# A change to a kernel

A Trainium2 kernel in raw Bass. Each change is traced through the code before it is run; then its result is given, and at the end why.

## The inputs

From the reference program:

~~~python
kernel_name = 'mk_vit_tower_postln_d1_tok_img1024_r4_32d1c8'
~~~

The reference program's inputs, by name, type and shape:

~~~text
x: float32 [16, 3, 96, 96]
L0_tok_ln1_w: float32 [768]
L0_tok_W: float32 [256, 768]
L0_tok_ln2_w: float32 [256]
L0_attn_Wq: float32 [2048, 256]
L0_attn_Wk: float32 [2048, 256]
L0_attn_Wv: float32 [2048, 256]
L0_attn_Wo: float32 [256, 2048]
L0_attn_lambda_q1: float32 [8, 128]
L0_attn_lambda_k1: float32 [8, 128]
L0_attn_lambda_q2: float32 [8, 128]
L0_attn_lambda_k2: float32 [8, 128]
L0_attn_rms_scale: float32 [256]
L0_ffn_Wg: float32 [256, 8]
L0_ffn_W1: float32 [8, 256, 352]
L0_ffn_W2: float32 [8, 256, 352]
L0_ffn_W3: float32 [8, 352, 256]
L0_ffn_Ws1: float32 [256, 704]
L0_ffn_Ws2: float32 [256, 704]
L0_ffn_Ws3: float32 [704, 256]
~~~

## The kernel

This version passes the check below. Parts that the changes do not touch are left out, as marked.

~~~python
from contextlib import ExitStack
import concourse.bass as bass
from concourse import mybir
F32 = mybir.dt.float32
F32R = mybir.dt.float32r
U32 = mybir.dt.uint32
ACT = mybir.ActivationFunctionType
ALU = mybir.AluOpType
AX_X = mybir.AxisListType.X
P = 128
IMAGES = 16
IMG_TOK = 36
TOK = IMAGES * IMG_TOK
TILES = 5
TROWS = [min(P, TOK - P * t) for t in range(TILES)]
D = 256
DC = D // P
PATCH = 768
KC = PATCH // P
HEADS = 8
# ... lines 21 to 27 stand in the diff
SHARED0 = 64
CHUNKS = 28
SHARED_CHUNKS = 6
EPS = 1e-5
LAMBDA_INIT = 0.8 - 0.6 * 0.7408182206817179
SCALE = 1.0 / 128 ** 0.5
OUT_C = 1.0 - LAMBDA_INIT
def build(nc, x, tokw, consts, pe_tab, g2, wqk, wv, wo, ident_d, masks, wg, s12, s3, w12, w3, out):
    ctx = ExitStack()
    with ctx:
        def sb(name, shape, dt=F32):
            return ctx.enter_context(nc.sbuf_tensor(name, shape, dt))
        def sem(name):
            return ctx.enter_context(nc.semaphore(name))
        region = sb("region", [P, TILES * PATCH])
        xr = region[:, :].rearrange("p (t f) -> p t f", t=TILES)
        xg_raw = region[0:GRP, 0:2 * GRPS * D].rearrange("p (g d) -> p g d", d=D)
        gates = region[:, 0:4 * TOK].rearrange("p (s n) -> p s n", s=4)
        split_region = sb("split_region", [P, 2 * KC * TOK], F32R)
        xT = [split_region[:, i * KC * TOK:(i + 1) * KC * TOK].rearrange("p (k n) -> p k n", k=KC) for i in range(2)]
        h2T = [split_region[:, i * DC * TOK:(i + 1) * DC * TOK].rearrange("p (k n) -> p k n", k=DC) for i in range(2)]
        base12 = 2 * DC * TOK
# ... lines 50 to 59 left out
        ident = sb("ident", [P, P])
        ones = sb("ones", [P, P])
        pet = sb("pet", [P, TILES, D])
        g2b = sb("g2b", [P, D])
        mask_raw = sb("mask_raw", [2, GRP + HALF])
        mask = sb("mask", [2, GRP + HALF], F32R)
# ... lines 66 to 71 left out
        hT = [sb(f"hT{i}", [P, DC, TOK], F32R) for i in range(2)]
# ... lines 73 to 76 left out
        qk_raw = sb("qk_raw", [P, 2, 4 * D])
        v_raw = sb("v_raw", [P, 2, 2 * D])
        o_raw = sb("o_raw", [P, 2, 2 * D])
        qks = [sb(f"qks{i}", [P, 2, 4 * D], F32R) for i in range(2)]
        vs = [sb(f"vs{i}", [P, 2, 2 * D], F32R) for i in range(2)]
        os_ = [sb(f"os{i}", [P, 2, 2 * D], F32R) for i in range(2)]
        qkT = [sb(f"qkT{i}", [P, 4, HALF], F32R) for i in range(2)]
        prob = sb("prob", [GRP, 2 * GRPS, GRP])
        smax = sb("smax", [GRP, 2 * GRPS])
        ssum = sb("ssum", [GRP, 2 * GRPS])
        rsum = sb("rsum", [GRP, 2 * GRPS])
        attn = sb("attn", [GRP, GRPS, GRP])
        aT = [sb(f"aT{i}", [GRP, HALF], F32R) for i in range(2)]
        axT = [sb(f"axT{i}", [P, DC, HALF], F32R) for i in range(2)]
        oT = [sb(f"oT{i}", [P, 2, DC, TOK], F32R) for i in range(2)]
        sq = sb("sq", [P, DC, HALF])
        sqs = sb("sqs", [P, 2, TOK])
        ms = sb("ms", [P, TILES])
        rinv = sb("rinv", [P, TILES])
        wgr = sb("wgr", [P, DC, EXPERTS])
        wgs = [sb(f"wgs{i}", [P, DC, EXPERTS], F32R) for i in range(2)]
        logit = sb("logit", [P, TILES, EXPERTS])
        top = sb("top", [P, TILES, 8])
        topi = sb("topi", [P, TILES, 8], U32)
        topf = sb("topf", [P, TILES, 2])
        iota = sb("iota", [P, EXPERTS])
# ... lines 103 to 108 stand in the diff
        sil = ffn_rows[:, 0:TOK].rearrange("p (s n) -> p s n", s=2)
        hraw = ffn_rows[:, TOK:2 * TOK].rearrange("p (s n) -> p s n", s=2)
        hh = [a[:, :, :].rearrange("p k d -> p (k d)")[:, 0:TOK].rearrange("p (s n) -> p s n", s=2) for a in tws]
        yT = tw[:, :, :].rearrange("p k d -> p (k d)")[:, 0:DC * TOK].rearrange("p (k n) -> p k n", k=DC)
        ax = tw[:, :, :].rearrange("p k d -> p (k d)")[0:GRP, 0:GRPS * D].rearrange("p (g d) -> p g d", g=GRPS)
        ps = ctx.enter_context(nc.psum_tensor("ps", [P, 8, 512], F32))
        h_dram = nc.dram_tensor("h_scratch", (TOK, D), F32, kind="Internal").ap()
        g_dram = nc.dram_tensor("gate_scratch", (EXPERTS * 11, TOK), F32, kind="Internal").ap()
        ld_const = sem("ld_const")
        ld_mask = sem("ld_mask")
        ld_tw = sem("ld_tw")
        h_stored = sem("h_stored")
        ld_xg = sem("ld_xg")
        g_stored = sem("g_stored")
        out_stored = sem("out_stored")
        mem_ready = sem("mem_ready")
        stat1 = sem("stat1")
        rstd1 = sem("rstd1")
        rstd2 = sem("rstd2")
        rstd3 = sem("rstd3")
# ... lines 129 to 138 left out
        stat2 = sem("stat2")
# ... lines 140 to 175 left out
        pe_o = sem("pe_o")
        act_hi = sem("act_hi")
        act_o = sem("act_o")
        dve_o = sem("dve_o")
        pool_sq = sem("pool_sq")
        pe_stat = sem("pe_stat")
        dve_stat = sem("dve_stat")
        pool_rinv = sem("pool_rinv")
        pe_f = sem("pe_f")
        dve_f = sem("dve_f")
        hi_qk = sem("hi_qk")
        lo_qk = sem("lo_qk")
        hi_v = sem("hi_v")
        lo_v = sem("lo_v")
        hi_o = sem("hi_o")
        lo_o = sem("lo_o")
        stat3 = sem("stat3")
        h2_ready = sem("h2_ready")
        pe_h2t = sem("pe_h2t")
# ... lines 195 to 200 stand in the diff
        pe_gt = sem("pe_gt")
        gt_ready = sem("gt_ready")
        hi_12 = sem("hi_12")
        lo_12 = sem("lo_12")
        hi_3 = sem("hi_3")
        lo_3 = sem("lo_3")
        pe_up = sem("pe_up")
        act_sil = sem("act_sil")
        pool_gate = sem("pool_gate")
        dve_h = sem("dve_h")
        act_h = sem("act_h")
        dve_hl = sem("dve_hl")
        pe_dn = sem("pe_dn")
        y_ready = sem("y_ready")
        pe_yt = sem("pe_yt")
        y_tok = sem("y_tok")
        stat4 = sem("stat4")
        y_done = sem("y_done")
        iota_ready = sem("iota_ready")
        ld_x = [sem(f"ld_x{t}") for t in range(TILES)]
        ld_qk = [sem(f"ld_qk{i}") for i in range(2)]
# ... lines 222 to 227 left out
        def tcols(t):
            return slice(P * t, P * t + TROWS[t])
# ... lines 230 to 232 left out
        def _(sp):
            for t in range(TILES):
                sp.dma_start(xr[0:TROWS[t], t, :], x[P * t:P * t + TROWS[t], :]).then_inc(ld_x[t], 16)
                if t == 0:
                    sp.dma_start(ident[:], ident_d).then_inc(ld_ident, 16)
                    sp.dma_start(cst[:], consts).then_inc(ld_tw, 16)
                    sp.dma_start(tw[:], tokw).then_inc(ld_tw, 16)
            sp.dma_start(qk_raw[:, 0, :], wqk[0, :, :]).then_inc(ld_qk[0], 16)
            sp.dma_start(g2b[:], g2.broadcast_to([P, D])).then_inc(ld_const, 16)
            sp.dma_start(pet[:, 0:4, :], pe_tab[0:512, :].rearrange("(t p) d -> p t d", p=P)).then_inc(ld_const, 16)
            sp.dma_start(pet[0:64, 4, :], pe_tab[512:TOK, :]).then_inc(ld_const, 16)
            sp.dma_start(wgr[:], wg).then_inc(ld_const, 16)
            sp.dma_start(mask_raw[:], masks).then_inc(ld_mask, 16)
            sp.dma_start(qk_raw[:, 1, :], wqk[1, :, :]).then_inc(ld_qk[1], 16)
# ... lines 247 to 249 left out
            for t in range(TILES):
                sp.wait_ge(h_ready, t + 1)
                sp.dma_start(h_dram[P * t:P * t + TROWS[t], :], h[0:TROWS[t], t, :]).then_inc(h_stored, 16)
# ... lines 253 to 258 left out
            def head_pair(i):
                for r in range(2):
                    hd = 2 + 2 * i + r
                    sp.wait_ge(lo_qk, 2 * i + r + 1)
                    sp.dma_start(qk_raw[:, r, :], wqk[bass.ds(hd, 1), :, :].rearrange("a p n -> p (a n)")).then_inc(ld_qk[r], 16)
# ... lines 264 to 269 left out
            def load_gate(i, r):
                for b in range(4):
                    sp.dma_start(gates[32 * b:32 * b + 32, r, :],
                                 g_dram[bass.ds(4 * i + b, 1), :].broadcast_to([32, TOK])).then_inc(ld_g[r], 16)
# ... lines 274 to 281 left out
            sp.dma_start(g_dram.rearrange("(e k) n -> e k n", k=11),
                         gateT[:, :].unsqueeze(1).broadcast_to([EXPERTS, 11, TOK])).then_inc(g_stored, 16)
            load_w(5, 1)
            sp.wait_ge(g_stored, 16)
            for r in range(4):
                load_gate(r, r)
            for c in range(6, 10):
                load_w(c, c % 2)
            def gate_rest(c, r4):
                sp.wait_ge(pool_gate, 2 * (c - 4 - SHARED_CHUNKS) + 2)
                load_gate(c - SHARED_CHUNKS, r4)
                load_w(c, r4 % 2)
            with sp.Fori(0, 4) as i:
                for r in range(4):
                    gate_rest(10 + 4 * i + r, r)
            for r in range(2):
                gate_rest(26 + r, r)
            for t in range(TILES):
                sp.wait_ge(y_done, t + 1)
                sp.dma_start(out[P * t:P * t + TROWS[t], :], h[0:TROWS[t], t, :]).then_inc(out_stored, 16)
            sp.wait_ge(out_stored, 16 * TILES)
        def mm3(o, lhs, rhs, first, last):
            nc.tensor.matmul(o, lhs[0], rhs[0], start=first, stop=False)
            nc.tensor.matmul(o, lhs[0], rhs[1], start=False, stop=False)
# ... lines 306 to 314 stand in the diff
                pe.wait_ge(xn_ready, t + 1)
                if t >= 2:
                    pe.wait_ge(dve_t, 2 * (t - 1))
                for k in range(KC):
                    l = nc.tensor.transpose(ps[:, 2 * (t % 2) + k // 3, P * (k % 3):P * (k % 3) + n],
                                            xr[0:n, t, P * k:P * k + P], ident[0:n, 0:n])
                    if k % 3 == 2:
                        l.then_inc(pe_t, 1)
            def token_product(t):
                n = TROWS[t]
                pe.wait_ge(dve_t, 2 * (t + 1))
                if t == 0:
                    pe.wait_ge(tw_lo, KC)
                if t >= 3:
                    pe.wait_ge(h_part, t - 2)
                for k in range(KC):
                    l = mm3(ps[0:n, 4 + t % 3, 0:D], [a[:, k, tcols(t)] for a in xT], [a[:, k, :] for a in tws],
                            k == 0, k == KC - 1)
                l.then_inc(pe_z, 1)
            def h_transposes(t):
                n = TROWS[t]
                pe.wait_ge(h_ready, t + 1)
                if t >= 1:
                    pe.wait_ge(dve_ht, t)
                for k in range(DC):
                    l = nc.tensor.transpose(ps[:, 7, P * k:P * k + n], h[0:n, t, P * k:P * k + P], ident[0:n, 0:n])
                l.then_inc(pe_ht, 1)
            def lambda_sums():
                pe.wait_ge(mem_ready, 1)
                pe.wait_ge(lam_prod, 1)
# ... lines 345 to 350 stand in the diff
            token_product(1)
            patch_transposes(3)
            token_product(2)
            patch_transposes(4)
            pe.wait_ge(lam_exp, 1)
            h_transposes(0)
            token_product(3)
            h_transposes(1)
            token_product(4)
            h_transposes(2)
            def project(u, it, j):
                hd, hs, bank = u // 2, (u // 2) % 2, j
                if j == 0:
                    pe.wait_ge(lo_qk, hd + 1 + 2 * it)
                    if u <= 1:
                        pe.wait_ge(dve_ht, 3 if u == 0 else TILES)
                if u >= 3:
                    if j < 2:
                        pe.wait_ge(dve_ax, 2 * (u - 3) + j + 1 + 8 * it)
                    else:
                        pe.wait_ge(dve_o, 2 * (u - 3) + j - 1 + 8 * it)
                c0 = (j % 2) * 2 * D + (j // 2) * P
                cols = slice(HALF * (u % 2), HALF * (u % 2) + HALF)
                for k in range(DC):
                    l = mm3(ps[:, bank, 0:HALF], [a[:, hs, c0 + k * D:c0 + k * D + P] for a in qks],
                            [a[:, k, cols] for a in hT], k == 0, k == DC - 1)
                l.then_inc(pe_q, 1)
            def scores(u, it):
# ... lines 379 to 383 left out
                for j in range(2):
                    nc.tensor.matmul(ps[0:GRP, 4 + j, 0:HALF], mask[:, 0:GRP], mask[:, GRP:GRP + HALF], start=True, stop=False)
                    for g in range(GRPS):
                        c = slice(GRP * g, GRP * g + GRP)
                        l = mm3(ps[0:GRP, 4 + j, c], [a[:, 2 * j, c] for a in qkT], [a[:, 2 * j + 1, c] for a in qkT],
                                False, g == GRPS - 1)
                l.then_inc(pe_s, 1)
            def attn_transpose(s, it):
# ... lines 392 to 398 left out
                for g in range(GRPS):
                    l = nc.tensor.transpose(ps[0:GRP, 6, GRP * g:GRP * g + GRP], attn[:, g, :], ident[0:GRP, 0:GRP])
                l.then_inc(pe_pt, 1)
            def attend(u, it):
# ... lines 403 to 405 left out
                for b in range(2):
# ... lines 407 to 410 left out
                    for g in (2 * b, 2 * b + 1):
                        l = mm3(ps[0:GRP, b, D * (g % 2):D * (g % 2) + D], [a[:, GRP * g:GRP * g + GRP] for a in aT],
                                [a[:, GRPS * (u % 2) + g, :] for a in xg], True, True)
                    l.then_inc(pe_av, 1)
            def ax_transposes(u, it):
                pe.wait_ge(act_av, 2 * u + 2 + 8 * it)
                for k in range(DC):
                    for g in range(GRPS):
                        l = nc.tensor.transpose(ps[:, k, GRP * g:GRP * g + GRP], ax[:, g, P * k:P * k + P],
                                                ident[0:GRP, 0:GRP])
                    l.then_inc(pe_ax, 1)
            def values(u, it):
# ... lines 423 to 426 left out
                for e in range(DC):
# ... lines 428 to 431 left out
                    for k in range(DC):
                        l = mm3(ps[:, 2 + e, 0:HALF], [a[:, hs, k * D + P * e:k * D + P * e + P] for a in vs],
                                [a[:, k, :] for a in axT], k == 0, k == DC - 1)
                    l.then_inc(pe_o, 1)
            def sum_squares(hd, t, bank):
                return nc.tensor.matmul(ps[0:TROWS[t], bank, t:t + 1], sqs[:, hd % 2, tcols(t)], ones[:, 0:1],
# ... lines 438 to 445 left out
            def output_tile(hd, t, bank):
                for k in range(DC):
                    l = mm3(ps[0:TROWS[t], bank, 0:D], [a[:, hd % 2, k, tcols(t)] for a in oT],
                            [a[:, hd % 2, k * D:k * D + D] for a in os_], k == 0, k == DC - 1)
                l.then_inc(pe_f, 1)
            def output_tiles(hd, it, tiles):
                for t in tiles:
# ... lines 453 to 457 left out
                    elif t == 1:
                        pe.wait_ge(dve_stat, hd + 1 + 2 * it)
# ... lines 460 to 477 left out
                    square_sums((s - 3) // 2, it)
                if 1 <= s <= UNITS:
                    attend(s - 1, it)
                if s >= 3:
                    if s % 2 == 1:
                        output_tiles((s - 3) // 2, it, (0, 1, 2))
                    else:
                        output_tiles((s - 4) // 2, it, (3, 4))
                if 1 <= s <= UNITS:
                    ax_transposes(s - 1, it)
                if s + 1 < UNITS:
                    scores(s + 1, it)
                if 1 <= s <= UNITS:
                    values(s - 1, it)
            for s in range(0, 4):
                step(s)
            with pe.Fori(0, 2) as i:
                for r in range(4):
                    step(4 + r, i)
# ... lines 497 to 502 stand in the diff
            attend(14, 0)
            output_tiles(6, 0, (2, 3))
            ax_transposes(14, 0)
            output_tiles(6, 0, (4,))
# ... lines 507 to 512 stand in the diff
                l = sum_squares(7, t, 5)
            l.then_inc(pe_stat, 1)
            pe.wait_ge(lo_o, HEADS)
            pe.wait_ge(dve_o, 30)
# ... lines 517 to 522 stand in the diff
                pe.wait_ge(h2_ready, t + 1)
                for k in range(DC):
# ... lines 525 to 530 stand in the diff
            pe.wait_ge(dve_stat, HEADS)
            for t in range(2, TILES):
                l = sum_squares(7, t, 5)
            l.then_inc(pe_stat, 1)
            pe.wait_ge(dve_o, 2 * UNITS)
            pe.wait_ge(dve_f, 36)
            output_tile(7, 2, 6)
# ... lines 538 to 543 stand in the diff
                c, cs, m = v // 2, (v // 2) % 2, up_rows(v // 2)
                cols = slice(HALF * (v % 2), HALF * (v % 2) + HALF)
                if v <= 1:
                    pe.wait_ge(dve_h2t, 3 + 2 * v)
                if v % 2 == 0:
                    pe.wait_ge(lo_12, c + 1 + 2 * it)
                if v >= 2:
                    pe.wait_ge(act_sil, v - 1 + 4 * it)
                for i in range(2):
                    if v >= 2 and i == 1:
                        pe.wait_ge(dve_h, v - 1 + 4 * it)
                    for k in range(DC):
                        l = mm3(ps[0:m, 2 * (v % 2) + i, 0:HALF], [a[:, cs, i, k, 0:m] for a in w12s],
                                [a[:, k, cols] for a in h2T], k == 0, k == DC - 1)
                    l.then_inc(pe_up, 1)
            def down(v, it=0):
                c, cs, m = v // 2, (v // 2) % 2, up_rows(v // 2)
                if v % 2 == 0:
                    pe.wait_ge(lo_3, c + 1 + 2 * it)
                pe.wait_ge(dve_hl, v + 1 + 4 * it)
                for k in range(DC):
                    l = mm3(ps[:, 4 + 2 * (v % 2) + k, 0:HALF], [a[0:m, cs, P * k:P * k + P] for a in w3s],
                            [a[0:m, v % 2, :] for a in hh], c == 0, c == CHUNKS - 1)
                l.then_inc(pe_dn, 1)
# ... lines 568 to 579 stand in the diff
            down(1)
# ... lines 581 to 587 stand in the diff
            for t in range(TILES):
# ... lines 589 to 594 stand in the diff
                    up(6 + r, i)
                    down(4 + r, i)
            for v in range(52, 56):
                if v + 2 < 2 * CHUNKS:
                    up(v + 2)
                down(v)
            for t in range(TILES):
                n = TROWS[t]
                pe.wait_ge(y_ready, 4)
                if t >= 4:
                    pe.wait_ge(y_tok, t - 3)
                for k in range(DC):
                    l = nc.tensor.transpose(ps[0:n, t % 4, P * k:P * k + P], yT[:, k, tcols(t)], ident[:, :])
                l.then_inc(pe_yt, 1)
        @block.scalar
        def _(act):
            def copy(o, i, scale=1.0):
                return nc.scalar.activation(o, i, ACT.Copy, scale=scale)
            def patch_apply(t):
                n = TROWS[t]
                act.wait_ge(nmr_ready, t + 1)
                nc.scalar.activation(xr[0:n, t, :], xr[0:n, t, :], ACT.Identity, bias=nmr[0:n, t:t + 1],
                                     scale=rstd[0:n, t:t + 1]).then_inc(xn_ready, 1)
            def patches_hi(t):
                n = TROWS[t]
                for b in range(2):
                    act.wait_ge(pe_t, 2 * t + b + 1)
                    copy(xT[0][:, 3 * b:3 * b + 3, tcols(t)],
                         ps[:, 2 * (t % 2) + b, 0:384].rearrange("p (k n) -> p k n", k=3)[:, :, 0:n]).then_inc(act_t, 1)
            def h_hi(t):
                n = TROWS[t]
                act.wait_ge(pe_ht, t + 1)
                copy(hT[0][:, :, tcols(t)],
                     ps[:, 7, 0:D].rearrange("p (k n) -> p k n", k=DC)[:, :, 0:n]).then_inc(act_ht, 1)
            patch_apply(0)
            act.wait_ge(ld_tw, 32)
            for k in range(KC):
                copy(tws[0][:, k, :], tw[:, k, :], gam1[:, k:k + 1]).then_inc(tw_hi, 1)
            patches_hi(0)
            patch_apply(1)
            act.wait_ge(pe_lam, 1)
# ... lines 636 to 648 stand in the diff
            def proj_hi(u, it, j):
                act.wait_ge(pe_q, 4 * u + j + 1 + 16 * it)
                copy(qkT[0][:, j, :], ps[:, j, 0:HALF]).then_inc(act_q, 1)
            def step(s, it=0):
                if s + 1 < UNITS:
                    proj_hi(s + 1, it, 0)
                    proj_hi(s + 1, it, 1)
                if 1 <= s <= UNITS:
                    act.wait_ge(pe_pt, s + 4 * it)
                    copy(aT[0][:], ps[0:GRP, 6, 0:HALF]).then_inc(act_pt, 1)
                if s + 1 < UNITS:
                    proj_hi(s + 1, it, 2)
                    proj_hi(s + 1, it, 3)
                if 0 <= s < UNITS:
                    act.wait_ge(dve_sub, s + 1 + 4 * it)
                    nc.scalar.activation(prob[:], prob[:], ACT.Exp, scale=SCALE).then_inc(act_exp, 1)
                if 1 <= s <= UNITS:
                    u = s - 1
                    for b in range(2):
# ... lines 668 to 670 left out
                        copy(ax[:, 2 * b:2 * b + 2, :], ps[0:GRP, b, 0:2 * D].rearrange("p (g d) -> p g d", g=2)).then_inc(act_av, 1)
                if s % 2 == 1 and (s + 3) // 2 < HEADS:
# ... lines 673 to 675 left out
                    act.wait_ge(ld_qk[hd % 2], 16 * (hd // 2 + 1 + it))
                    copy(qks[0][:, hd % 2, :], qk_raw[:, hd % 2, :]).then_inc(hi_qk, 1)
                if s % 2 == 0 and s < UNITS:
# ... lines 679 to 682 left out
                    copy(vs[0][:, hd % 2, :], v_raw[:, hd % 2, :]).then_inc(hi_v, 1)
                if 1 <= s <= UNITS:
                    for k in range(DC):
                        act.wait_ge(pe_ax, 2 * u + k + 1 + 8 * it)
                        copy(axT[0][:, k, :], ps[:, k, 0:HALF]).then_inc(act_ax, 1)
                    for e in range(DC):
                        act.wait_ge(pe_o, 2 * u + e + 1 + 8 * it)
                        copy(oT[0][:, (u // 2) % 2, e, HALF * (u % 2):HALF * (u % 2) + HALF], ps[:, 2 + e, 0:HALF],
# ... lines 691 to 693 left out
                        nc.scalar.activation(sq[:, e, :], ps[:, 2 + e, 0:HALF], ACT.Square).then_inc(act_o, 1)
                if s % 2 == 0 and s < UNITS:
# ... lines 696 to 698 left out
                    copy(os_[0][:, hd % 2, :], o_raw[:, hd % 2, :]).then_inc(hi_o, 1)
# ... lines 700 to 703 left out
            act.wait_ge(ld_qk[1], 16)
            copy(qks[0][:, 1, :], qk_raw[:, 1, :]).then_inc(hi_qk, 1)
            step(0)
            act.wait_ge(ld_xg, 16)
            for i in range(2):
                copy(xg[0][:, GRPS * i:GRPS * i + GRPS, :], xg_raw[:, GRPS * i:GRPS * i + GRPS, :]).then_inc(xg_hi, 1)
# ... lines 710 to 716 left out
            for t in range(TILES):
                n = TROWS[t]
                act.wait_ge(pe_h2t, t + 1)
                copy(h2T[0][:, :, tcols(t)],
                     ps[:, t, 0:D].rearrange("p (k n) -> p k n", k=DC)[:, :, 0:n]).then_inc(act_h2t, 1)
            def silu(v, it=0):
# ... lines 723 to 726 left out
                nc.scalar.activation(sil[0:m, v % 2, :], ps[0:m, 2 * (v % 2), 0:HALF], ACT.Silu).then_inc(act_sil, 1)
            def hidden_hi(v, it=0):
# ... lines 729 to 732 left out
                copy(hh[0][0:m, v % 2, :], hraw[0:m, v % 2, :]).then_inc(act_h, 1)
# ... lines 734 to 744 left out
            for k in range(DC):
                copy(yT[:, k, HALF:TOK], ps[:, 6 + k, 0:HALF]).then_inc(y_ready, 1)
        @block.vector
        def _(dve):
            V = nc.vector
            V.memset(mhalf[:], -0.5)
            V.memset(ones[:], 1.0)
# ... lines 752 to 759 left out
            def tok_weights_lo():
                for k in range(KC):
                    dve.wait_ge(tw_hi, k + 1)
                    V.scalar_tensor_tensor(tws[1][:, k, :], tw[:, k, :], gam1[:, k:k + 1], tws[0][:, k, :].bitcast(F32),
                                           ALU.mult, ALU.subtract).then_inc(tw_lo, 1)
            def patch_norm(t):
                n = TROWS[t]
# ... lines 767 to 772 left out
            def patches_lo(t):
                n = TROWS[t]
                for b in range(2):
                    dve.wait_ge(act_t, 2 * t + b + 1)
                    c = slice(3 * b, 3 * b + 3)
                    V.tensor_tensor(xT[1][:, c, tcols(t)],
                                    ps[:, 2 * (t % 2) + b, 0:384].rearrange("p (k n) -> p k n", k=3)[:, :, 0:n],
                                    xT[0][:, c, tcols(t)].bitcast(F32), ALU.subtract).then_inc(dve_t, 1)
            def token_stats(t):
                n = TROWS[t]
                dve.wait_ge(pe_z, t + 1)
                V.bn_stats(bns[0:n, t, 0, :], ps[0:n, 4 + t % 3, 0:D]).then_inc(stat2, 1)
                dve.wait_ge(stat2, 2 * t + 1)
                dve.wait_ge(xn_ready, t + 1)
                V.bn_aggr(mv[0:n, t, :], bns[0:n, t, 0, :]).then_inc(stat2, 1)
            def token_norm(t):
                n = TROWS[t]
                if t == 0:
                    dve.wait_ge(ld_const, 16 * 4)
                dve.wait_ge(stat2, 2 * t + 2)
                V.scalar_tensor_tensor(h[0:n, t, :], ps[0:n, 4 + t % 3, 0:D], mv[0:n, t, 0:1], g2b[0:n, :],
                                       ALU.subtract, ALU.mult).then_inc(h_part, 1)
                dve.wait_ge(h_part, t + 1)
                dve.wait_ge(rstd2, t + 1)
                V.scalar_tensor_tensor(h[0:n, t, :], h[0:n, t, :], rstd[0:n, t:t + 1], pet[0:n, t, :],
                                       ALU.mult, ALU.add).then_inc(h_ready, 1)
            def h_lo(t):
                n = TROWS[t]
                dve.wait_ge(act_ht, t + 1)
                V.tensor_tensor(hT[1][:, :, tcols(t)],
                                ps[:, 7, 0:D].rearrange("p (k n) -> p k n", k=DC)[:, :, 0:n],
                                hT[0][:, :, tcols(t)].bitcast(F32), ALU.subtract).then_inc(dve_ht, 1)
# ... lines 805 to 828 left out
            V.tensor_tensor(nlam[:], lexp[:, HEADS:2 * HEADS], lexp[:, 0:HEADS], ALU.subtract).then_inc(lam_part, 1)
# ... lines 830 to 833 left out
            s_view = ps[0:GRP, 4:6, 0:HALF].rearrange("p j (g n) -> p j g n", g=GRPS)
# ... lines 835 to 841 left out
            def subtract_max(u, it):
# ... lines 843 to 845 left out
                for j in range(2):
                    l = V.tensor_tensor(p_view[:, j, :, :], s_view[:, j, :, :],
                                        stats_view(smax)[:, j, :].unsqueeze(2).broadcast_to([GRP, GRPS, GRP]), ALU.subtract)
# ... lines 849 to 859 left out
            def proj_lo(u, it, j):
                dve.wait_ge(act_q, 4 * u + j + 1 + 16 * it)
                V.tensor_tensor(qkT[1][:, j, :], ps[:, j, 0:HALF], qkT[0][:, j, :].bitcast(F32),
                                ALU.subtract).then_inc(dve_q, 1)
            def add_tile(t, bank):
                n = TROWS[t]
                V.scalar_tensor_tensor(h[0:n, t, :], ps[0:n, bank, 0:D], rinv[0:n, t:t + 1], h[0:n, t, :],
# ... lines 867 to 875 left out
            def attn_lo(u, it):
                dve.wait_ge(act_pt, u + 1 + 4 * it)
                V.tensor_tensor(aT[1][:], ps[0:GRP, 6, 0:HALF], aT[0][:].bitcast(F32), ALU.subtract).then_inc(dve_pt, 1)
            def mean_squares(rows, cols, bank):
                c = 1.0 / (OUT_C * OUT_C)
                return V.tensor_scalar(ms[0:rows, cols], ps[0:rows, bank, cols], c / D, EPS * c, ALU.mult, ALU.add)
            def ax_lo(u, it):
                for k in range(DC):
                    dve.wait_ge(act_ax, 2 * u + k + 1 + 8 * it)
                    V.tensor_tensor(axT[1][:, k, :], ps[:, k, 0:HALF], axT[0][:, k, :].bitcast(F32),
                                    ALU.subtract).then_inc(dve_ax, 1)
            def o_lo(u, it):
                cols = slice(HALF * (u % 2), HALF * (u % 2) + HALF)
                for e in range(DC):
                    dve.wait_ge(act_o, 2 * u + e + 1 + 8 * it)
                    V.scalar_tensor_tensor(oT[1][:, (u // 2) % 2, e, cols], ps[:, 2 + e, 0:HALF], rms[:, e:e + 1],
                                           oT[0][:, (u // 2) % 2, e, cols].bitcast(F32),
                                           ALU.mult, ALU.subtract).then_inc(dve_o, 1)
            def step(s, it=0):
# ... lines 895 to 904 left out
                if s % 2 == 1 and s >= 3:
# ... lines 906 to 910 left out
                    mean_squares(64, slice(4, 5), 7).then_inc(dve_stat, 1)
# ... lines 912 to 941 left out
            V.tensor_copy(wgs[0][:], wgr[:]).then_inc(wg_split, 1)
            dve.wait_ge(wg_split, 1)
            V.tensor_tensor(wgs[1][:], wgr[:], wgs[0][:].bitcast(F32), ALU.subtract).then_inc(wg_split, 1)
            row_max(0, 0)
            step(0)
            def groups_lo(i):
                g = slice(GRPS * i, GRPS * i + GRPS)
                dve.wait_ge(xg_hi, i + 1)
                V.tensor_tensor(xg[1][:, g, :], xg_raw[:, g, :], xg[0][:, g, :].bitcast(F32), ALU.subtract).then_inc(xg_lo, 1)
# ... lines 951 to 970 left out
            def split3_lo(c, it=0):
                m = up_rows(c)
                dve.wait_ge(hi_3, c + 1 + 2 * it)
                V.tensor_tensor(w3s[1][0:m, c % 2, :], r3[0:m, c % 2, :], w3s[0][0:m, c % 2, :].bitcast(F32),
                                ALU.subtract).then_inc(lo_3, 1)
            def norm_stats(t, done):
                n = TROWS[t]
# ... lines 978 to 980 left out
            def normalise(t):
                n = TROWS[t]
                dve.wait_ge(rstd3, t + 1)
                V.tensor_scalar(h[0:n, t, :], h[0:n, t, :], mv[0:n, t, 0:1], rstd[0:n, t:t + 1],
                                ALU.subtract, ALU.mult).then_inc(h2_ready, 1)
            def h2_lo(t):
                n = TROWS[t]
                dve.wait_ge(act_h2t, t + 1)
                V.tensor_tensor(h2T[1][:, :, tcols(t)],
                                ps[:, t, 0:D].rearrange("p (k n) -> p k n", k=DC)[:, :, 0:n],
                                h2T[0][:, :, tcols(t)].bitcast(F32), ALU.subtract).then_inc(dve_h2t, 1)
# ... lines 992 to 1003 left out
            mean_squares(64, slice(4, 5), 7).then_inc(dve_stat, 1)
# ... lines 1005 to 1014 left out
            mean_squares(P, slice(0, 2), 5).then_inc(dve_stat, 1)
# ... lines 1016 to 1020 left out
            ax_lo(15, 0)
            for t in range(2):
                dve.wait_ge(dve_f, 36 + t)
                norm_stats(t, stat3)
            o_lo(15, 0)
            for t in range(2):
                normalise(t)
            dve.wait_ge(pe_stat, 9)
            mean_squares(P, slice(2, 4), 5)
            mean_squares(64, slice(4, 5), 5).then_inc(dve_stat, 1)
            for t in range(2):
                h2_lo(t)
            dve.wait_ge(pool_rinv, 9)
            for t in range(2, TILES):
                dve.wait_ge(pe_f, 36 + t)
                add_tile(t, (6, 7, 4)[t - 2])
                dve.wait_ge(dve_f, 36 + t)
                norm_stats(t, stat3)
            for t in range(2, TILES):
                normalise(t)
# ... lines 1041 to 1047 stand in the diff
                dve.wait_ge(dve_small, 1)
                for t in range(TILES):
                    l = V.max(top[:, t, :], logit[:, t, :])
                l.then_inc(dve_small, 1)
                dve.wait_ge(dve_small, 2)
                V.tensor_tensor(prb[:, :, 0:1], top[:, :, 1:2], top[:, :, 0:1], ALU.subtract).then_inc(dve_small, 1)
                for t in range(TILES):
                    l = V.max_index(topi[:, t, :], top[:, t, :], logit[:, t, :])
                l.then_inc(dve_small, 1)
                dve.wait_ge(dve_small, 4)
                V.tensor_copy(topf[:], topi[:, :, 0:2]).then_inc(dve_small, 1)
                dve.wait_ge(act_small, 1)
                V.tensor_scalar(prb[:, :, 2:3], prb[:, :, 1:2], 1.0, None, ALU.add).then_inc(dve_small, 1)
                dve.wait_ge(dve_small, 6)
                V.reciprocal(prb[:, :, 2:3], prb[:, :, 2:3]).then_inc(dve_small, 1)
                dve.wait_ge(dve_small, 7)
                V.tensor_tensor(prb[:, :, 3:4], prb[:, :, 1:2], prb[:, :, 2:3], ALU.mult).then_inc(dve_small, 1)
                dve.wait_ge(dve_small, 8)
                for t in range(TILES):
# ... lines 1067 to 1072 left out
            def hidden(v, it=0):
# ... lines 1074 to 1076 left out
                else:
                    dve.wait_ge(pool_gate, v - 2 * SHARED_CHUNKS + 1 + 4 * it)
                dve.wait_ge(pe_up, 2 * v + 2 + 8 * it)
                if v >= 2:
                    dve.wait_ge(act_h, v - 1 + 4 * it)
                    dve.wait_ge(dve_hl, v - 1 + 4 * it)
                V.tensor_tensor(hraw[0:m, v % 2, :], ps[0:m, 2 * (v % 2) + 1, 0:HALF], sil[0:m, v % 2, :],
                                ALU.mult).then_inc(dve_h, 1)
            def hidden_lo(v, it=0):
                m = up_rows(v // 2)
                dve.wait_ge(act_h, v + 1 + 4 * it)
                V.tensor_tensor(hh[1][0:m, v % 2, :], hraw[0:m, v % 2, :], hh[0][0:m, v % 2, :].bitcast(F32),
                                ALU.subtract).then_inc(dve_hl, 1)
            def ffn_step(v, it=0):
                if v % 2 == 1 and v // 2 + 2 < CHUNKS:
                    split12_hi(v // 2 + 2, it)
                hidden(v, it)
                if v % 2 == 1 and v // 2 + 1 < CHUNKS:
                    split3_hi(v // 2 + 1, it)
# ... lines 1096 to 1101 stand in the diff
            for v in range(2, 5):
                ffn_step(v)
            dve.wait_ge(pe_gt, 1)
            V.tensor_copy(gateT[:, 0:384], ps[0:EXPERTS, 0, 0:384])
            V.tensor_copy(gateT[:, 384:TOK], ps[0:EXPERTS, 1, 0:192]).then_inc(gt_ready, 1)
            for v in range(5, 2 * SHARED_CHUNKS):
                ffn_step(v)
            with dve.Fori(0, 10) as i:
                for r in range(4):
                    ffn_step(2 * SHARED_CHUNKS + r, i)
            for v in range(52, 56):
                ffn_step(v)
            dve.wait_ge(pe_dn, 2 * CHUNKS)
            for k in range(DC):
                V.tensor_copy(yT[:, k, 0:HALF], ps[:, 4 + k, 0:HALF]).then_inc(y_ready, 1)
            for t in range(TILES):
                n = TROWS[t]
                dve.wait_ge(pe_yt, t + 1)
                V.tensor_tensor(h[0:n, t, :], ps[0:n, t % 4, 0:D], h[0:n, t, :], ALU.add).then_inc(y_tok, 1)
                dve.wait_ge(y_tok, t + 1)
                norm_stats(t, stat4)
            for t in range(TILES):
                n = TROWS[t]
                dve.wait_ge(rstd4, t + 1)
                V.tensor_scalar(h[0:n, t, :], h[0:n, t, :], mv[0:n, t, 0:1], rstd[0:n, t:t + 1],
                                ALU.subtract, ALU.mult).then_inc(y_done, 1)
        @block.gpsimd
        def _(pool):
            G = nc.gpsimd
            steps = [0]
            def lo(o, i, hi, done):
                return G.tensor_tensor(o, i, hi.bitcast(F32), ALU.subtract).then_inc(done, 1)
            def inv_std(t, done, start, ready):
                pool.wait_ge(done, start + 2 * t + 2)
                n = TROWS[t]
                G.tensor_scalar(mv[0:n, t, 1:2], mv[0:n, t, 1:2], EPS, 1.0, ALU.add, ALU.mult).then_inc(eps_added, 1)
                steps[0] += 1
                pool.wait_ge(eps_added, steps[0])
                G.tensor_tensor(rstd[0:n, t:t + 1], mv[0:n, t, 1:2], mhalf[0:n, 0:1], ALU.pow).then_inc(ready, 1)
            G.iota(iota[:], pattern=[[1, EXPERTS]], base=0, channel_multiplier=0,
                   allow_small_or_imprecise_dtypes=True).then_inc(iota_ready, 1)
            def neg_mean_over_std(t):
                n = TROWS[t]
                inv_std(t, stat1, 0, rstd1)
                G.tensor_scalar(nmr[0:n, t:t + 1], mv[0:n, t, 0:1], -1.0, 1.0, ALU.mult, ALU.mult).then_inc(neg_mean, 1)
                pool.wait_ge(neg_mean, t + 1)
                pool.wait_ge(rstd1, t + 1)
                G.tensor_tensor(nmr[0:n, t:t + 1], nmr[0:n, t:t + 1], rstd[0:n, t:t + 1], ALU.mult).then_inc(nmr_ready, 1)
# ... lines 1150 to 1161 stand in the diff
                G.tensor_tensor(prob[:], prob[:], rsum[:, :].unsqueeze(2).broadcast_to([GRP, 2 * GRPS, GRP]),
                                ALU.mult).then_inc(pool_mul, 1)
                pool.wait_ge(pool_mul, u + 1 + 4 * it)
                if u >= 1:
                    pool.wait_ge(pe_pt, u + 4 * it)
                G.tensor_tensor(attn[:], prob[:, 0:GRPS, :], prob[:, GRPS:2 * GRPS, :], ALU.add).then_inc(pool_attn, 1)
            def add_squares(u, it):
                pool.wait_ge(act_o, 2 * u + 2 + 8 * it)
                G.tensor_tensor(sqs[:, (u // 2) % 2, HALF * (u % 2):HALF * (u % 2) + HALF], sq[:, 0, :], sq[:, 1, :],
                                ALU.add).then_inc(pool_sq, 1)
            def step(s, it=0):
                if s % 2 == 0 and (s + 2) // 2 < HEADS:
                    hd = (s + 2) // 2
                    pool.wait_ge(hi_qk, hd + 1 + 2 * it)
                    lo(qks[1][:, hd % 2, :], qk_raw[:, hd % 2, :], qks[0][:, hd % 2, :], lo_qk)
                if s % 2 == 1 and 0 <= s - 1 < UNITS:
                    hd = (s - 1) // 2
                    pool.wait_ge(hi_v, hd + 1 + 2 * it)
                    lo(vs[1][:, hd % 2, :], v_raw[:, hd % 2, :], vs[0][:, hd % 2, :], lo_v)
                    pool.wait_ge(hi_o, hd + 1 + 2 * it)
                    lo(os_[1][:, hd % 2, :], o_raw[:, hd % 2, :], os_[0][:, hd % 2, :], lo_o)
                if s % 2 == 1 and s >= 3:
                    hd = (s - 3) // 2
                    pool.wait_ge(dve_stat, hd + 1 + 2 * it)
                    if hd >= 1:
                        pool.wait_ge(dve_f, 5 * hd + 10 * it)
                    G.tensor_tensor(rinv[:], ms[:], mhalf[:], ALU.pow).then_inc(pool_rinv, 1)
# ... lines 1189 to 1197 left out
            def split12_lo(c, it=0):
                m = up_rows(c)
                pool.wait_ge(hi_12, c + 1 + 2 * it)
                lo(w12s[1][:, c % 2, :, :, 0:m], r12[:, c % 2, :, :, 0:m], w12s[0][:, c % 2, :, :, 0:m], lo_12)
# ... lines 1202 to 1206 left out
            pool.wait_ge(dve_stat, 7)
            pool.wait_ge(dve_f, 30)
            G.tensor_tensor(rinv[:], ms[:], mhalf[:], ALU.pow).then_inc(pool_rinv, 1)
            pool.wait_ge(hi_v, HEADS)
            lo(vs[1][:, 1, :], v_raw[:, 1, :], vs[0][:, 1, :], lo_v)
            weigh(15, 0)
            pool.wait_ge(hi_o, HEADS)
            lo(os_[1][:, 1, :], o_raw[:, 1, :], os_[0][:, 1, :], lo_o)
            add_squares(14, 0)
            pool.wait_ge(dve_stat, 8)
            pool.wait_ge(dve_f, 35)
            G.tensor_tensor(rinv[:, 0:2], ms[:, 0:2], mhalf[:, 0:2], ALU.pow).then_inc(pool_rinv, 1)
            inv_std(0, stat3, 0, rstd3)
            inv_std(1, stat3, 0, rstd3)
            add_squares(15, 0)
            pool.wait_ge(dve_stat, 9)
            G.tensor_tensor(rinv[:, 2:5], ms[:, 2:5], mhalf[:, 2:5], ALU.pow).then_inc(pool_rinv, 1)
            for t in range(2, TILES):
                inv_std(t, stat3, 0, rstd3)
            def ffn_step(v, it=0):
                if v >= 2 * SHARED_CHUNKS:
# ... lines 1228 to 1232 left out
                    cols = slice(HALF * (v % 2), HALF * (v % 2) + HALF)
                    G.tensor_tensor(sil[:, v % 2, :], sil[:, v % 2, :], gates[:, (c - SHARED_CHUNKS) % 4, cols],
# ... lines 1235 to 1241 left out
            def ffn_step8(v, i):
                c = v // 2
                cols = slice(HALF * (v % 2), HALF * (v % 2) + HALF)
# ... lines 1245 to 1247 left out
                G.tensor_tensor(sil[:, v % 2, :], sil[:, v % 2, :], gates[:, (c - SHARED_CHUNKS) % 4, cols],
# ... lines 1249 to 1256 left out
            for t in range(TILES):
                inv_std(t, stat4, 0, rstd4)
def kernel(**inputs):
# ... lines 1260 to 1265 left out
    a["x"] = c(f["x"].reshape(16, 3, 6, 16, 6, 16).transpose(0, 2, 4, 1, 3, 5).reshape(TOK, PATCH))
# ... lines 1267 to 1281 left out
    a["ident"] = np.eye(P, dtype=np.float32)
    masks = np.zeros((2, GRP + HALF), np.float32)
# ... lines 1284 to 1288 left out
    a["wg"] = c(f["L0_ffn_Wg"].reshape(DC, P, EXPERTS).transpose(1, 0, 2))
# ... lines 1290 to 1299 left out
    order = ["x", "tokw", "consts", "pe_tab", "g2", "wqk", "wv", "wo", "ident", "masks", "wg", "s12", "s3", "w12", "w3"]
    args = [nc.dram_tensor(f"in_{n}", a[n].shape, F32, kind="ExternalInput").ap() for n in order]
    out = nc.dram_tensor("out", (TOK, D), F32, kind="ExternalOutput").ap()
# ... lines 1303 to 1305 left out
~~~

## The check

Each version is built for the chip and then run in the instruction-level simulator with its race detector on. The run must end, and the outputs must be finite and agree with the reference within bounds. A version can fail by a data race, a semaphore race, a deadlock, NaN or inf, wrong values, a read of memory that it has not written, or a refusal by the build. The simulator fills memory that was never written with NaN and refuses most reads of bytes that still belong to an earlier tile.

## Change 1, to the kernel above

~~~diff
--- before.py
+++ after.py
@@ -21,7 +21,6 @@
 HALF = TOK // 2
 GRP = 2 * IMG_TOK
 F_BANK = (6, 7, 6, 7, 6)
-WARM_UP = 15
 GRPS = HALF // GRP
 UNITS = 2 * HEADS
 EXPERTS = 8
@@ -103,6 +102,7 @@
         prb = sb("prb", [P, TILES, 4])
         gate = sb("gate", [P, 2, TILES, EXPERTS])
         gateT = sb("gateT", [EXPERTS, TOK])
+        logitT = sb("logitT", [EXPERTS, TOK])
         r12 = sb("r12", [P, 2, 2, DC, P])
         r3 = sb("r3", [P, 2, D])
         ffn_rows = pet[:, :, :].rearrange("p t d -> p (t d)")
@@ -195,6 +195,7 @@
         act_h2t = sem("act_h2t")
         dve_h2t = sem("dve_h2t")
         pe_route = sem("pe_route")
+        logit_t = sem("logit_t")
         dve_small = sem("dve_small")
         act_small = sem("act_small")
         gate_ready = sem("gate_ready")
@@ -306,9 +307,11 @@
             return nc.tensor.matmul(o, lhs[1], rhs[0], start=False, stop=last)
         @block.tensor
         def _(pe):
+            def keep_busy(n, bank):
+                for _ in range(n):
+                    nc.tensor.matmul(ps[:, bank, 0:P], ones[:, :], ones[:, :], start=True, stop=True)
             pe.wait_ge(mem_ready, 1)
-            for _ in range(WARM_UP):
-                nc.tensor.matmul(ps[:, 7, 0:P], ones[:, :], ones[:, :], start=True, stop=True)
+            keep_busy(16, 7)
             pe.wait_ge(ld_ident, 16)
             def patch_transposes(t):
                 n = TROWS[t]
@@ -345,6 +348,7 @@
                 nc.tensor.matmul(ps[:, 7, 0:2 * HEADS], ones[:, :], lprod[:, :], start=True, stop=True).then_inc(pe_lam, 1)
             patch_transposes(0)
             lambda_sums()
+            keep_busy(20, 6)
             patch_transposes(1)
             token_product(0)
             patch_transposes(2)
@@ -497,6 +501,7 @@
             for s in range(12, 15):
                 step(s)
             attn_transpose(15, 0)
+            keep_busy(10, 0)
             square_sums(6, 0)
             pe.wait_ge(dve_pt, 15)
             output_tiles(6, 0, (0, 1))
@@ -507,6 +512,7 @@
             values(14, 0)
             pe.wait_ge(dve_f, 35)
             attn_transpose(16, 0)
+            keep_busy(12, 0)
             attend(15, 0)
             pe.wait_ge(pool_sq, 15)
             for t in range(2):
@@ -517,6 +523,7 @@
             output_tile(7, 0, 6)
             output_tile(7, 1, 7)
             ax_transposes(15, 0)
+            keep_busy(8, 5)
             values(15, 0)
             def h2_transposes(t):
                 n = TROWS[t]
@@ -525,6 +532,7 @@
                     l = nc.tensor.transpose(ps[:, t, P * k:P * k + n], h[0:n, t, P * k:P * k + P], ident[0:n, 0:n])
                 l.then_inc(pe_h2t, 1)
             pe.wait_ge(dve_ax, 2 * UNITS)
+            keep_busy(12, 0)
             h2_transposes(0)
             h2_transposes(1)
             pe.wait_ge(pool_sq, UNITS)
@@ -538,6 +546,7 @@
             pe.wait_ge(dve_f, 37)
             output_tile(7, 3, 7)
             output_tile(7, 4, 4)
+            keep_busy(10, 5)
             for t in range(2, TILES):
                 h2_transposes(t)
             def up(v, it=0):
@@ -568,12 +577,17 @@
             up(0)
             up(1)
             pe.wait_ge(wg_split, 2)
-            for t in range(TILES):
+            for b in range(2):
                 for k in range(DC):
-                    l = mm3(ps[0:TROWS[t], 6, EXPERTS * t:EXPERTS * t + EXPERTS], [a[:, k, tcols(t)] for a in h2T],
-                            [a[:, k, :] for a in wgs], k == 0, k == DC - 1)
+                    l = mm3(ps[0:EXPERTS, 6 + b, 0:HALF], [a[:, k, :] for a in wgs],
+                            [a[:, k, HALF * b:HALF * b + HALF] for a in h2T], k == 0, k == DC - 1)
             l.then_inc(pe_route, 1)
             up(2)
+            pe.wait_ge(logit_t, 2)
+            for t in range(TILES):
+                l = nc.tensor.transpose(ps[0:TROWS[t], 6, EXPERTS * t:EXPERTS * t + EXPERTS], logitT[:, tcols(t)],
+                                        ident[0:EXPERTS, 0:EXPERTS])
+            l.then_inc(pe_route, 1)
             down(0)
             up(3)
             pe.wait_ge(dve_small, 1)
@@ -581,7 +595,6 @@
             up(4)
             down(2)
             up(5)
-            down(3)
             pe.wait_ge(gate_ready, 1)
             pe.wait_ge(act_sil, 5)
             pe.wait_ge(dve_h, 5)
@@ -589,6 +602,7 @@
                 l = nc.tensor.transpose(ps[0:EXPERTS, t // 3, P * (t % 3):P * (t % 3) + TROWS[t]],
                                         gate[0:TROWS[t], 0, t, :], ident[0:TROWS[t], 0:TROWS[t]])
             l.then_inc(pe_gt, 1)
+            down(3)
             pe.wait_ge(gt_ready, 1)
             with pe.Fori(0, 12) as i:
                 for r in range(4):
@@ -636,13 +650,13 @@
             nc.scalar.activation(lexp[:], ps[:, 7, 0:2 * HEADS], ACT.Exp).then_inc(lam_exp, 1)
             patches_hi(1)
             patch_apply(2)
+            act.wait_ge(ld_qk[0], 16)
+            copy(qks[0][:, 0, :], qk_raw[:, 0, :]).then_inc(hi_qk, 1)
             patch_apply(3)
             patches_hi(2)
             patch_apply(4)
             patches_hi(3)
             h_hi(0)
-            act.wait_ge(ld_qk[0], 16)
-            copy(qks[0][:, 0, :], qk_raw[:, 0, :]).then_inc(hi_qk, 1)
             patches_hi(4)
             h_hi(1)
             h_hi(2)
@@ -1041,7 +1055,7 @@
             for t in range(2, TILES):
                 h2_lo(t)
             def route():
-                dve.wait_ge(pe_route, 1)
+                dve.wait_ge(pe_route, 2)
                 dve.wait_ge(iota_ready, 1)
                 V.tensor_copy(logit[:, 0:4, :], ps[:, 6, 0:32].rearrange("p (t e) -> p t e", e=EXPERTS))
                 V.tensor_copy(logit[0:64, 4, :], ps[0:64, 6, 32:40]).then_inc(dve_small, 1)
@@ -1096,6 +1110,9 @@
                 hidden_lo(v, it)
                 if v % 2 == 1 and v // 2 + 1 < CHUNKS:
                     split3_lo(v // 2 + 1, it)
+            dve.wait_ge(pe_route, 1)
+            for b in range(2):
+                V.tensor_copy(logitT[:, HALF * b:HALF * b + HALF], ps[0:EXPERTS, 6 + b, 0:HALF]).then_inc(logit_t, 1)
             ffn_step(0)
             ffn_step(1)
             route()
@@ -1150,12 +1167,12 @@
             pool.wait_ge(mem_ready, 1)
             for t in range(4):
                 neg_mean_over_std(t)
+            pool.wait_ge(hi_qk, 1)
+            G.tensor_tensor(qks[1][:, 0, 0:2 * D], qk_raw[:, 0, 0:2 * D], qks[0][:, 0, 0:2 * D].bitcast(F32), ALU.subtract)
             inv_std(0, stat2, 0, rstd2)
             neg_mean_over_std(4)
-            inv_std(1, stat2, 0, rstd2)
-            pool.wait_ge(hi_qk, 1)
-            lo(qks[1][:, 0, :], qk_raw[:, 0, :], qks[0][:, 0, :], lo_qk)
-            for t in range(2, TILES):
+            lo(qks[1][:, 0, 2 * D:4 * D], qk_raw[:, 0, 2 * D:4 * D], qks[0][:, 0, 2 * D:4 * D], lo_qk)
+            for t in range(1, TILES):
                 inv_std(t, stat2, 0, rstd2)
             def weigh(u, it):
                 pool.wait_ge(dve_r, u + 1 + 4 * it)
~~~

### Trace

1. Hunks in diff order.
 - `WARM_UP` is removed. `logitT` [8, 576] F32 (2304 bytes per partition) and semaphore `logit_t` are added.
 - PE: helper `keep_busy(n, bank)` writes `ps[:, bank, 0:128]` from `ones`. The calls are (16,7), (20,6), (10,0), (12,0), (8,5), (12,0), (10,5).
 - PE router: two products of 288 columns into banks 6 and 7 on partitions 0-7 raise `pe_route` to 1. After `logit_t` 2, five transposes of `logitT` into bank 6 raise it to 2.
 - PE: `down(3)` moves behind the gate transposes.
 - ACT: the first `qks[0]` copy moves ahead of `patch_apply(3)`.
 - DVE: `route` waits for `pe_route` 2, and two copies bank 6/7 to `logitT` precede `ffn_step(0)`.
 - Pool: the low half of `qks` head 0 is made in two parts, and the second increments `lo_qk`.

2. `keep_busy(16, 7)` stands behind `pe.wait_ge(mem_ready, 1)`, where the old loop stood. The `ones` memset comes earlier in the DVE code, and the incrementing line is left out. `WARM_UP` has no other printed use.

3. Is bank 6 free for `keep_busy(20, 6)`? `patch_transposes` uses banks 0-3, `lambda_sums` bank 7, and `token_product(t)` bank `4 + t % 3`, so bank 6 is first needed by t = 2, later on the same engine. No other engine has had a reason to read bank 6 yet. This closes.

4. Is bank 0 free for `keep_busy(10, 0)` after `attn_transpose(15, 0)`? Step 14 ends with `values(13)`, which reads both `axT` parts. Its wait is in left-out lines, but `axT[1]` is written by `ax_lo`, the last reader of bank 0. `attend(14)` overwrites bank 0 next, before any other wait on the `ax` readers shown. The call (12,0) after `attn_transpose(16, 0)` stands likewise behind `values(14)`. The call (12,0) before `h2_transposes(0)` stands directly behind `pe.wait_ge(dve_ax, 2 * UNITS)`, 32, so `ax_lo(15)` has finished. The first two rest partly on unseen waits; the third is closed.

5. `keep_busy(8, 5)` comes after `ax_transposes(15, 0)`. Bank 5 then holds `sum_squares(7, t, 5)` in columns 0 and 1, announced by `pe_stat`, and DVE reads them in `mean_squares(P, slice(0, 2), 5).then_inc(dve_stat, 1)`. Is that read ordered before the new write? PE's printed waits in between are `lo_o` 8, `dve_o` 30 and `act_av` 32. `pe.wait_ge(dve_stat, HEADS)` comes only after `h2_transposes(1)`. If `o_lo(14)` stands on DVE after the read, `dve_o` 30 would order it; if before, nothing would. The DVE lines 1005 to 1014 and 1016 to 1020 are left out, so this one stays open.

6. `keep_busy(10, 5)` comes after `output_tile(7, 4, 4)`. The PE lines from the previous use of bank 5 are all printed:
 - `l = sum_squares(7, t, 5)` for t = 2, 3, 4 and `l.then_inc(pe_stat, 1)`, which takes `pe_stat` to 9;
 - `pe.wait_ge(dve_o, 2 * UNITS)`, 32, and `pe.wait_ge(dve_f, 36)`, then `output_tile(7, 2, 6)`;
 - `pe.wait_ge(dve_f, 37)`, then `output_tile(7, 3, 7)` and `output_tile(7, 4, 4)`;
 - `keep_busy(10, 5)`.
 `output_tile` and `sum_squares` are printed where it matters: `output_tile` has no wait in it.

7. The DVE side is printed as well: `ax_lo(15, 0)`, `norm_stats` for t = 0, 1 behind `dve_f` 36 and 37, `o_lo(15, 0)` taking `dve_o` to 32, `normalise` for 0 and 1, then `dve.wait_ge(pe_stat, 9)` and `mean_squares(P, slice(2, 4), 5)` and `mean_squares(64, slice(4, 5), 5).then_inc(dve_stat, 1)`. These read `ps[0:128, 5, 2:4]` and `ps[0:64, 5, 4:5]`.

8. Does either PE wait cover those reads? `dve_f` 37 is waited for by DVE itself before `o_lo(15)`, and `dve_o` 32 comes out of `o_lo(15)`; both precede the reads. The signal that follows the reads is `dve_stat` 9, and PE's last wait on that semaphore is for 8. The first wait PE meets after the filler, `h2_ready` 3, is behind it and cannot help. So from `pe_stat` 9 onwards DVE's reads of columns 2-4 and PE's overwrite of columns 0-127 in bank 5 run with no edge between them.

9. Is it a harmless overlap? The filler has start set and writes 128 into every column, so a late read would take 128 in place of the sum of squares. The Trainium skill's PSUM page also states that a TensorE write and a VectorE access to one bank and quadrant at once raise a collision error, whatever the columns. Before the change, PE's next accesses were `h2_transposes(2)` to `(4)` in banks 2-4, away from bank 5.

10. Remaining places. Router: banks 6 and 7 were last read by `add_tile`, and `up(1)` waits for `dve_h2t` 5, later on DVE. `logitT` is written by two DVE copies that raise `logit_t` to 2, before PE's transposes; bank 6 is rewritten only after those copies. `down(1)` into banks 6 and 7 waits for `dve_small` 1, after the logit reads. `up(2)` needs `dve_h` 1 from `ffn_step(0)`, which precedes `route`, so no cycle appears.

11. `down(3)`: DVE reaches `pe_gt` after `ffn_step(4)`, whose inputs `up(4)` and `act_sil` come before PE's gate transposes. The `gate_ready` wait remains. No cycle on the printed lines.

12. `qks` head 0: Pool waits for `hi_qk` 1 and the second part alone increments. The halves are disjoint, and each core does its share of the first before the second. The GPSIMD page says completion requires all eight cores, so the second's completion covers the first. ACT's copy needs only `ld_qk[0]` and follows `patch_apply(2)`, whose `nmr_ready` 3 Pool makes before its new wait. This closes.

13. Weighing: step 8 is an unordered pair fully visible on both engines, independent of unseen lines; step 5 may be a second. Deadlock and router suspicions closed. The forecast is a data race on PSUM bank 5, met at the end of attention, before any output is compared.

Verdict before the run: it fails with a data race (chance of passing: 4 in 100).

### Result

The version failed with a data race.

~~~text
PsumBankConflict: PSUM bank conflict (core 0): PE WRITE(ps) and the earlier DVE READ(ps) both use PSUM bank 5, partitions 0-31, and nothing orders them: the earlier instruction is DVE instruction #375 and engine PE is only synchronized with DVE instructions through #374.
Prior Instruction I-3937 : DVE TensorScalarPtr wait:S[pool_rinv]>=7 out=[dt.float32@ms_set:[[5, 128], [1, 2]]] in=[dt.float32@ps_set+2560:[[4096, 128], [1, 2]], 0.009404298634425882, 0.00002407500450413026] op0=AluOpType.mult reverse0=False op1=AluOpType.add reverse1=False apply_transpose=False is_tensor_scalar_addr=False is_scalar_tensor_tensor=False is_tensor_tensor_scan=False negate_second_output=False  update:S[dve_stat]++1
Current Instruction I-2184 :  PE Matmult out=[dt.float32@ps_set+2560:[[4096, 128], [1, 128]]] in=[dt.float32@ones_set:[[128, 128], [1, 128]], dt.float32@ones_set:[[128, 128], [1, 128]]] start_tensor_calc=True stop_tensor_calc=True tile_size=(128, 128) tile_position=(0, 0) 
~~~

## Trying a fix

Step 5: DVE #375 is `mean_squares(P, slice(0, 2), 5)`; PE, ordered only through #374, is `keep_busy(8, 5)`; offset 2560 is bank 5. Step 8's `keep_busy(10, 5)` repeats the slip. Both fillers need banks whose readers PE already follows: likely 4, then 2 behind `dve_o` 32.

~~~diff
--- before.py
+++ after.py
@@ -524,5 +524,5 @@
             output_tile(7, 1, 7)
             ax_transposes(15, 0)
-            keep_busy(8, 5)
+            keep_busy(8, 4)
             values(15, 0)
             def h2_transposes(t):
@@ -547,5 +547,5 @@
             output_tile(7, 3, 7)
             output_tile(7, 4, 4)
-            keep_busy(10, 5)
+            keep_busy(10, 2)
             for t in range(2, TILES):
                 h2_transposes(t)
~~~

Bank 4's last readers, the score reads of unit 15, feed `attn`, which `attn_transpose(16, 0)` consumes; its wait is left out. Bank 2's readers end with `o_lo(15, 0)`, covered by `dve_o` 32. `output_tile(7, 4, 4)` and `h2_transposes(2)` overwrite the filler. No wait or count changes, so no new cycle, and bank 5's sums and written bits stay untouched. A fault hidden in the router or the fillers in bank 0 remains possible. Chance of passing: 87 in 100.

The patched version passed the check.

The pass confirms that the two bank moves clear both unordered pairs and that the other fillers and the router raise no objection; the patched version was not run on a chip. It cures the fault with no added wait, and all filler counts stay. Neither hunk was tested alone. "Both fillers need banks" is too strong: waits for `dve_stat` 8 and 9 would also order them. The bank 4 argument guesses at left-out waits. `output_tile(7, 4, 4)` overwrites the bank 4 filler only on partitions 0-63, since `TROWS[4]` is 64. The rest is harmless: nothing reads it before `h2_transposes(4)` and `down(0)` have overwritten it.

## Why change 1 failed

The message states the rule, and the Trainium skill's PSUM page agrees: two engines on one bank and quadrant need an order. Before the change, `pe.wait_ge(dve_stat, HEADS)` stood ahead of PE's next write to bank 5.

A chip could be harmed too. The page gives a collision error and wrong reads on overlap, and a late read would take 128 in place of the sums.

The trace in hindsight. The forecast was right. Step 5 found the reported pair but left it open, because the place of `o_lo(14)` stands in left-out lines. The message settles it: PE is ordered only through the instruction before the read.

Step 13 rests the forecast on step 8 and leaves step 5 at "may be a second". The reported pair is step 5's, and its filler comes earlier in PE's order.

Step 8's own race holds on recount: the signal is `dve_stat` 9 and PE's last wait was for 8. The message does not report it, and the patched version closes it by moving that filler to bank 2, behind `dve_o` 32.

Step 4 rested partly on left-out waits; the patched version keeps those fillers in bank 0, and its pass raises no objection there.

To carry over. When filler matmuls are put into a PSUM bank, find the last access, read or write, of that bank by each other engine and a semaphore raised by that access or by a later compute instruction of its engine, and check that PE is ordered behind it before the filler rather than at a later use of the bank.
